# A change to a kernel

A Trainium2 kernel in Tile for eight cores. Each change is traced through the code before it is run; then its result is given, and at the end why.

## The inputs

From the reference program:

~~~python
kernel_name = 'mk_seq_preln_d1_jaxref_r4_edf942'
_drawn_inputs = setup_float32
def setup_float32(seed: int=0):
    np.random.seed(seed)
    _w = jnp.asarray
    def _L0_attn_setup():
        import jax, jax.numpy as jnp
        import numpy as np
        import math
        B, S, D = (8, 512, 256)
        def _trunc_normal(key, shape, fan_in, fan_out):
            std = math.sqrt(2.0 / (fan_in + fan_out))
            return jax.random.truncated_normal(key, -3.0, 3.0, shape, jnp.float32) * std
        key = jax.random.key(0)
        kx, kq, kk, kv, ko = jax.random.split(key, 5)
        return {'in_features': jax.random.normal(kx, (B, S, D), jnp.float32), 'Wq': _trunc_normal(kq, (D, D), D, D), 'Wk': _trunc_normal(kk, (D, D), D, D), 'Wv': _trunc_normal(kv, (D, D), D, D), 'Wo': _trunc_normal(ko, (D, D), D, D)}
    _L0_attn_in = _L0_attn_setup()
    def _L0_ffn_setup():
        import jax, jax.numpy as jnp
        import numpy as np
        E = 8
        D = 256
        H = 512
        TOP_K = 2
        key = jax.random.key(0)
        k_x, k_g, k_w1, k_w2 = jax.random.split(key, 4)
        B, S = (4, 512)
        inp = {'input': jax.random.normal(k_x, (B, S, D), dtype=jnp.float32), 'Wg': jax.random.normal(k_g, (D, E), dtype=jnp.float32) * 0.02, 'W1': jax.random.normal(k_w1, (E, D, H), dtype=jnp.float32) * 0.02, 'b1': jnp.zeros((E, H), dtype=jnp.float32), 'W2': jax.random.normal(k_w2, (E, H, D), dtype=jnp.float32) * 0.02, 'b2': jnp.zeros((E, D), dtype=jnp.float32)}
        return inp
    _L0_ffn_in = _L0_ffn_setup()
    _d = {'L0_attn_in_features': _L0_attn_in['in_features'], 'L0_attn_Wq': _L0_attn_in['Wq'], 'L0_attn_Wk': _L0_attn_in['Wk'], 'L0_attn_Wv': _L0_attn_in['Wv'], 'L0_attn_Wo': _L0_attn_in['Wo'], 'L0_ffn_Wg': _L0_ffn_in['Wg'], 'L0_ffn_W1': _L0_ffn_in['W1'], 'L0_ffn_b1': _L0_ffn_in['b1'], 'L0_ffn_W2': _L0_ffn_in['W2'], 'L0_ffn_b2': _L0_ffn_in['b2']}
    _x0 = _d['L0_attn_in_features']
    _d['L0_attn_in_features'] = jax.random.normal(jax.random.fold_in(jax.random.key(0), 1), (1, 4096, 256), dtype=_x0.dtype)
    del _x0
    return _d
def setup_float32(seed=0):
    import zlib
    import numpy as np
    out = dict(_drawn_inputs(seed))
    spreads = {'L0_ffn_b1': (0.0, 0.365), 'L0_ffn_b2': (0.0, 0.1)}
    factors = {}
    for name, (base, spread) in spreads.items():
        noise = np.random.default_rng([zlib.crc32(name.encode()), seed]).standard_normal(out[name].shape)
        drawn = base * np.exp(spread * noise) if base else spread * noise
        out[name] = jnp.asarray(drawn.astype(out[name].dtype))
    for name, factor in factors.items():
        out[name] = (out[name] * factor).astype(out[name].dtype)
    return out
def setup_inputs():
    return {k: jnp.asarray(v).astype(jnp.bfloat16) for k, v in setup_float32(0).items()}
~~~

## The kernel

This version passes the check below. Lines that stand in the diff are not repeated here, as marked.

~~~python
import contextlib
import ml_dtypes
import numpy as np
import concourse.bass as bass
import concourse.tile as tile
from concourse import mybir
BF = mybir.dt.bfloat16
F32 = mybir.dt.float32
I32 = mybir.dt.int32
U32 = mybir.dt.uint32
ACT = mybir.ActivationFunctionType
ALU = mybir.AluOpType
# ... lines 13 to 20 stand in the diff
    nc = tc.nc
    x = ins["L0_attn_in_features"][0]
# ... lines 23 to 29 stand in the diff
            np.eye(128),
            (p < np.arange(128)[None, :]).astype(np.float64),
            np.broadcast_to(np.arange(1, CAP + 1)[None, :], (128, CAP)),
            np.broadcast_to(np.arange(8)[None, :], (128, 8)),
        ],
        axis=1,
    )
    cb_tab = nc.inline_tensor(cb_np.astype(ml_dtypes.bfloat16), name="cb_tab")
    st = contextlib.ExitStack()
    with st:
# ... lines 40 to 61 stand in the diff
        iota8 = cb[:, 256 + CAP:264 + CAP]
        wg = const.tile([128, 2, 8], BF, name="wg")
        nc.scalar.dma_start(out=wg[:], in_=ins["L0_ffn_Wg"].rearrange("(t p) e -> p t e", p=128))
        b1r = const.tile([32, 128], BF, name="b1r")
        nc.scalar.dma_start(out=b1r[:], in_=ins["L0_ffn_b1"].rearrange("e (t p) -> (e t) p", p=128))
        b2 = const.tile([8, 256], BF, name="b2")
        nc.scalar.dma_start(out=b2[:], in_=ins["L0_ffn_b2"][:, :])
        w1 = const.tile([128, 8, 2, 512], BF, name="w1")
# ... lines 70 to 326 stand in the diff
~~~

## The check

Each version is built for the chip and then run in the instruction-level simulator with its race detector on. The run must end, and the outputs must be finite and agree with the reference within bounds. A version can fail by a data race, a semaphore race, a deadlock, NaN or inf, wrong values, a read of memory that it has not written, or a refusal by the build. The simulator fills memory that was never written with NaN and refuses most reads of bytes that still belong to an earlier tile. Tile gives a tile its slot at its first write; tiles of one tag take their slots in the order in which the code first writes them, while other ready work may be reordered; a deadlock over slots is found when the kernel is built.

## Change 1, to the kernel above

~~~diff
--- before.py
+++ after.py
@@ -13,8 +13,8 @@
 AX = mybir.AxisListType
 EPS = 1e-5
 SCALE = 1.0 / 16.0
-BOUND = 60.0
 CAP = 64
+MAGIC = 0x5F3759DF
 def input_shard_spec():
     return {}
 def kernel(tc, ins, outs):
@@ -23,7 +23,7 @@
     out = outs[0][0]
     pid = nc.sync.partition_id()
     p = np.arange(128)[:, None]
-    mask_np = np.stack([(p <= 8 * np.arange(16)[None, :] + c) for c in range(8)])
+    mask_np = np.stack([(8 * (p % 16) + p // 16 <= 8 * np.arange(16)[None, :] + c) for c in range(8)])
     mask_tab = nc.inline_tensor(mask_np.astype(ml_dtypes.bfloat16), name="mask_tab")
     cb_np = np.concatenate(
         [
@@ -40,22 +40,23 @@
         const = st.enter_context(tc.sbuf_pool(name="const", bufs=1))
         work = st.enter_context(tc.sbuf_pool(name="work", bufs=3))
         ptp = st.enter_context(tc.sbuf_pool(name="ptp", bufs=4))
+        hp = st.enter_context(tc.sbuf_pool(name="hp", bufs=3))
+        yp = st.enter_context(tc.sbuf_pool(name="yp", bufs=2))
         ps_s = st.enter_context(tc.psum_pool(name="ps_s", bufs=3))
         ps_o = st.enter_context(tc.psum_pool(name="ps_o", bufs=1))
         ps_t = st.enter_context(tc.psum_pool(name="ps_t", bufs=3))
         xq = const.tile([128, 4, 256], BF, name="xq")
         xqv = x.rearrange("(j p c) d -> p j c d", p=128, c=8)
-        for j in range(4):
-            nc.sync.dma_start(out=xq[:, j:j + 1].unsqueeze(2), in_=xqv[:, j:j + 1, bass.ds(pid, 1), :])
-        mask = const.tile([128, 16], BF, name="mask")
-        nc.sync.dma_start(out=mask[:], in_=mask_tab[bass.ds(pid, 1), :, :].rearrange("o p i -> (o p) i"))
+        for js in (slice(0, 1), slice(1, 4)):
+            nc.sync.dma_start(out=xq[:, js].unsqueeze(2), in_=xqv[:, js, bass.ds(pid, 1), :])
         cb = const.tile([128, 128 + 128 + CAP + 8], BF, name="cb")
+        nc.scalar.dma_start(out=cb[:], in_=cb_tab[:, :])
         wts = {}
         for n in ("Wq", "Wk", "Wv", "Wo"):
             wts[n] = const.tile([128, 2, 256], BF, name=n)
             nc.scalar.dma_start(out=wts[n][:], in_=ins["L0_attn_" + n].rearrange("(t p) d -> p t d", p=128))
-            if n == "Wk":
-                nc.scalar.dma_start(out=cb[:], in_=cb_tab[:, :])
+        mask = const.tile([128, 16], BF, name="mask")
+        nc.sync.dma_start(out=mask[:], in_=mask_tab[bass.ds(pid, 1), :, :].rearrange("o p i -> (o p) i"))
         ident = cb[:, 0:128]
         upper = cb[:, 128:256]
         iota_c = cb[:, 256:256 + CAP]
@@ -70,257 +71,275 @@
         w2 = const.tile([128, 8, 4, 256], BF, name="w2")
         w1v = ins["L0_ffn_W1"].rearrange("e (t p) h -> p e t h", p=128)
         w2v = ins["L0_ffn_W2"].rearrange("e (t p) d -> p e t d", p=128)
-        ones_b = const.tile([128, 1], BF, name="ones_b")
-        nc.gpsimd.memset(ones_b[:], 1.0)
-        mhalf = const.tile([128, 1], F32, name="mhalf")
-        nc.gpsimd.memset(mhalf[:], -0.5)
-        def ln_tile(dst, src):
-            stats = work.tile([128, 6], F32, name="stats", bufs=4)
-            mv = work.tile([128, 2], F32, name="mv", bufs=4)
-            rstd = work.tile([128, 1], F32, name="rstd", bufs=4)
-            nc.vector.bn_stats(out=stats[:], in_=src)
-            nc.vector.bn_aggr(out=mv[:], in_=stats[:])
-            nc.gpsimd.tensor_scalar(out=rstd[:], in0=mv[:, 1:2], scalar1=EPS, scalar2=None, op0=ALU.add)
-            nc.gpsimd.tensor_tensor(out=rstd[:], in0=rstd[:], in1=mhalf[:], op=ALU.pow)
-            nc.vector.tensor_scalar(out=dst, in0=src, scalar1=mv[:, 0:1], scalar2=rstd[:], op0=ALU.subtract, op1=ALU.mult)
         xnq = [const.tile([128, 256], BF, name="xnq%d" % j) for j in range(4)]
+        xnqT = [const.tile([128, 16, 2, 8], BF, name="xnqT%d" % j) for j in range(4)]
         vn = [const.tile([128, 8, 256], BF, name="vn%d" % j) for j in range(4)]
-        with tc.collective(replica_groups=[list(range(8))], shared_outs=[v[:] for v in vn], sems=4) as cc:
-            incs = []
-            for j in range(4):
-                ln_tile(xnq[j][:], xq[:, j, :])
-                incs.append(
-                    cc.remote_dma_broadcast_einops(
-                        vn[j][:], xnq[j][:], remote_sem=cc.sems[j],
-                        repeat="R (a b) d -> S (b R) a d", sizes=dict(a=8, b=16),
-                    )
-                )
-            for j in range(4):
-                cc.wait_inc(cc.sems[j], incs[j], acquire=[vn[j][:]])
+        xnT = [const.tile([128, 8, 256], BF, name="xnT%d" % j) for j in range(4)]
+        qT = [const.tile([128, 2, 256], BF, name="qT%d" % h) for h in range(2)]
+        res = [const.tile([128, 256], BF, name="res%d" % j) for j in range(4)]
+        every = [const.tile([128, 8, 256], BF, name="every%d" % j) for j in range(4)]
+        cc = st.enter_context(tc.collective(replica_groups=[list(range(8))], shared_outs=[v[:] for v in vn + xnT + every], sems=12))
+        def rsqrt(y, v, n):
+            t = work.tile([128, n], F32, name="nt%d" % n)
+            ve = work.tile([128, n], F32, name="nv%d" % n)
+            nc.vector.tensor_scalar(out=ve[:], in0=v, scalar1=EPS, scalar2=None, op0=ALU.add)
+            nc.vector.tensor_scalar(out=t[:].bitcast(I32), in0=ve[:].bitcast(I32), scalar1=1, scalar2=None, op0=ALU.arith_shift_right)
+            nc.vector.tensor_scalar(out=y.bitcast(I32), in0=t[:].bitcast(I32), scalar1=-1, scalar2=MAGIC, op0=ALU.mult, op1=ALU.add)
+            for _ in range(2):
+                nc.vector.tensor_mul(t[:], y, y)
+                nc.vector.scalar_tensor_tensor(out=t[:], in0=t[:], scalar=-0.5, in1=ve[:], op0=ALU.mult, op1=ALU.mult)
+                nc.vector.scalar_tensor_tensor(out=y, in0=t[:], scalar=1.5, in1=y, op0=ALU.add, op1=ALU.mult)
+        def ln(dst, src, js):
+            n = len(js)
+            stats = work.tile([128, n, 6], F32, name="stats%d" % n)
+            mv = work.tile([128, n, 2], F32, name="mv%d" % n)
+            rstd = work.tile([128, n], F32, name="rstd%d" % n)
+            for i, j in enumerate(js):
+                nc.vector.bn_stats(out=stats[:, i, :], in_=src(j))
+                nc.vector.bn_aggr(out=mv[:, i, :], in_=stats[:, i, :])
+            rsqrt(rstd[:], mv[:, :, 1], n)
+            for i, j in enumerate(js):
+                nc.vector.tensor_scalar(out=dst(j), in0=src(j), scalar1=mv[:, i, 0:1], scalar2=rstd[:, i:i + 1], op0=ALU.subtract, op1=ALU.mult)
+        def send_keys(j):
+            pt = ps_t.tile([128, 2, 128], BF, name="ptq", tag="t")
+            for a in range(2):
+                nc.tensor.transpose(pt[:, a, :], xnq[j][:, 128 * a:128 * a + 128], ident)
+            nc.scalar.copy(xnqT[j][:].rearrange("p b k a -> p k a b"), pt[:].rearrange("p k (a b) -> p k a b", b=16))
+            inc = cc.remote_dma_broadcast_einops(xnT[j][:], xnqT[j][:].rearrange("p b k a -> p (b k a)"), remote_sem=cc.sems[j], repeat="R p f -> S p R f")
+            cc.wait_inc(cc.sems[j], inc, acquire=[xnT[j][:]])
+            nc.vector.memset(xnq[j][:, 255:256], 1.0)
+            inc = cc.remote_dma_broadcast_einops(
+                vn[j][:], xnq[j][:], remote_sem=cc.sems[4 + j], repeat="R (a b) d -> S (R b) a d", sizes=dict(a=8, b=16)
+            )
+            cc.wait_inc(cc.sems[4 + j], inc, acquire=[vn[j][:]])
+        def query(j):
+            pt = ps_t.tile([128, 2, 128], F32, name="ptq2", tag="t")
+            for a in range(2):
+                for k in range(2):
+                    nc.tensor.matmul(pt[:, a, :], lhsT=M[:, k, 128 * a:128 * a + 128], rhs=xnqT[j][:, :, k, :].rearrange("p b a -> p a b"), start=(k == 0), stop=(k == 1))
+            nc.scalar.copy(qT[j // 2][:, :, 128 * (j % 2):128 * (j % 2) + 128], pt[:])
+        ln(lambda j: xnq[j][:], lambda j: xq[:, j, :], [0])
+        send_keys(0)
         M = const.tile([128, 2, 256], BF, name="M")
         for a in range(2):
             pt = ps_t.tile([128, 256], F32, name="pt", tag="t")
             for k in range(2):
                 nc.tensor.matmul(pt[:], lhsT=wts["Wq"][:, k, 128 * a:128 * a + 128], rhs=wts["Wk"][:, k, :], start=(k == 0), stop=(k == 1))
             nc.scalar.copy(M[:, a, :], pt[:])
-        xnqT = const.tile([128, 2, 512], BF, name="xnqT")
-        qT = const.tile([128, 2, 512], BF, name="qT")
-        for h in range(2):
-            hs = slice(256 * h, 256 * h + 256)
-            pt = ps_t.tile([128, 2, 256], BF, name="ptq", tag="t")
-            for a in range(2):
-                for j in range(2):
-                    nc.tensor.transpose(pt[:, a, 128 * j:128 * j + 128], xnq[2 * h + j][:, 128 * a:128 * a + 128], ident)
-            nc.vector.tensor_copy(xnqT[:, :, hs], pt[:])
-            pt = ps_t.tile([128, 2, 256], F32, name="ptq2", tag="t")
-            for a in range(2):
-                for k in range(2):
-                    nc.tensor.matmul(pt[:, a, :], lhsT=M[:, k, 128 * a:128 * a + 128], rhs=xnqT[:, k, hs], start=(k == 0), stop=(k == 1))
-            nc.scalar.copy(qT[:, :, hs], pt[:])
+        query(0)
+        ln(lambda j: xnq[j][:], lambda j: xq[:, j, :], [1, 2, 3])
+        for j in range(1, 4):
+            send_keys(j)
+            query(j)
         Wov = const.tile([128, 2, 257], BF, name="Wov")
         WoT = const.tile([128, 2, 256], BF, name="WoT")
         wvl = const.tile([128, 2, 1], F32, name="wvl")
         wvd = const.tile([128, 2, 256], BF, name="wvd")
-        nc.gpsimd.tensor_copy(wvl[:], wts["Wv"][:, :, 255:256])
-        for k in range(2):
-            nc.gpsimd.tensor_scalar(out=wvd[:, k, :], in0=wts["Wv"][:, k, :], scalar1=wvl[:, k, :], scalar2=None, op0=ALU.subtract)
-        ptw = ps_t.tile([128, 2, 256], BF, name="ptw", tag="t")
-        for a in range(2):
-            for b in range(2):
-                nc.tensor.transpose(ptw[:, a, 128 * b:128 * b + 128], wts["Wo"][:, b, 128 * a:128 * a + 128], ident)
-        nc.scalar.copy(WoT[:], ptw[:])
-        pt = ps_t.tile([128, 2, 256], F32, name="ptv", tag="t")
-        for a in range(2):
+        b1t = const.tile([128, 32], F32, name="b1t")
+        def make_wov():
+            nc.vector.tensor_copy(wvl[:], wts["Wv"][:, :, 255:256])
             for k in range(2):
-                nc.tensor.matmul(pt[:, a, :], lhsT=wvd[:, k, 128 * a:128 * a + 128], rhs=WoT[:, k, :], start=(k == 0), stop=(k == 1))
-        nc.scalar.copy(Wov[:, :, 0:256], pt[:])
-        nc.gpsimd.memset(Wov[:, 0, 256:257], 0.0)
-        nc.gpsimd.tensor_copy(Wov[:, 1, 256:257], ident[:, 127:128])
-        ptb = ps_t.tile([128, 32], BF, name="ptb", tag="t")
-        nc.tensor.transpose(ptb[:], b1r[:], ident[:32, :32])
-        b1t = const.tile([128, 32], F32, name="b1t")
-        nc.scalar.copy(b1t[:], ptb[:])
-        xnT = [const.tile([128, 2, 512], BF, name="xnT%d" % a) for a in range(8)]
-        def key_chunk(a):
-            pt = ps_t.tile([128, 2, 512], BF, name="ptk", tag="t")
-            for k in range(2):
-                for j in range(4):
-                    nc.tensor.transpose(pt[:, k, 128 * j:128 * j + 128], vn[a // 2][:, 4 * (a % 2) + j, 128 * k:128 * k + 128], ident)
-            ev = nc.vector.tensor_copy(xnT[a][:], pt[:])
-            if a % 2 == 1:
-                nc.gpsimd.memset(vn[a // 2][:, :, 255:256], 1.0)
-            return ev
+                nc.vector.tensor_scalar(out=wvd[:, k, :], in0=wts["Wv"][:, k, :], scalar1=wvl[:, k, :], scalar2=None, op0=ALU.subtract)
+            ptw = ps_t.tile([128, 2, 256], BF, name="ptw", tag="t")
+            for a in range(2):
+                for b in range(2):
+                    nc.tensor.transpose(ptw[:, a, 128 * b:128 * b + 128], wts["Wo"][:, b, 128 * a:128 * a + 128], ident)
+            nc.vector.tensor_copy(WoT[:], ptw[:])
+            pt = ps_t.tile([128, 2, 256], F32, name="ptv", tag="t")
+            for a in range(2):
+                for k in range(2):
+                    nc.tensor.matmul(pt[:, a, :], lhsT=wvd[:, k, 128 * a:128 * a + 128], rhs=WoT[:, k, :], start=(k == 0), stop=(k == 1))
+            nc.vector.tensor_copy(Wov[:, :, 0:256], pt[:])
+            nc.gpsimd.memset(Wov[:, 0, 256:257], 0.0)
+            nc.gpsimd.tensor_copy(Wov[:, 1, 256:257], ident[:, 127:128])
+            ptb = ps_t.tile([128, 32], BF, name="ptb", tag="t")
+            nc.tensor.transpose(ptb[:], b1r[:], ident[:32, :32])
+            nc.vector.tensor_copy(b1t[:], ptb[:])
         OT = [const.tile([128, 2, 256], BF, name="OT%d" % h) for h in range(2)]
-        def attn_pair(h, g, o):
+        o = {}
+        marks = {}
+        def qk(h, g):
             c0 = max(0, 16 * (g - 16 * h))
             diag = g >= 16 * h
+            if g == 0:
+                o[h] = [ps_o.tile([128, 256], F32, name="oacc%d" % d, tag="o%d" % d) for d in range(2)]
             s = ps_s.tile([128, 2, 256], F32, name="s")
             for gi in range(2):
-                a, b = divmod(g + gi, 4)
-                for k in range(2):
-                    nc.tensor.matmul(s[:, gi, c0:], lhsT=xnT[a][:, k, 128 * b:128 * b + 128], rhs=qT[:, k, 256 * h + c0:256 * h + 256], start=(k == 0), stop=(k == 1))
+                a, b = divmod(g + gi, 8)
+                for k in range(2):
+                    mm = nc.tensor.matmul(s[:, gi, c0:], lhsT=xnT[a][:].rearrange("p r (b f) -> p (r b) f", f=16)[:, :, 8 * k + b], rhs=qT[h][:, k, c0:], start=(k == 0), stop=(k == 1))
+                    marks.setdefault((h, g), mm)
             pT = ptp.tile([128, 2, 256], BF, name="pT")
             nc.scalar.activation(pT[:, :, c0:], s[:, :, c0:], ACT.Exp, scale=SCALE)
             if diag:
                 for gi in range(2):
                     cs = c0 + 16 * gi
                     nc.vector.tensor_mul(pT[:, gi, cs:cs + 16], pT[:, gi, cs:cs + 16], mask[:])
+            return pT
+        def pv(h, g, pT):
+            c0 = max(0, 16 * (g - 16 * h))
+            diag = g >= 16 * h
             last = 16 * h + 14
             for gi in range(2):
                 cs = c0 + (16 * gi if diag else 0)
                 for d in range(2):
-                    nc.tensor.matmul(o[d][:, cs:], lhsT=vn[(g + gi) // 8][:, (g + gi) % 8, 128 * d:128 * d + 128], rhs=pT[:, gi, cs:], start=(g + gi == 0), stop=(g == last and gi == 1))
-        x2 = [const.tile([128, 256], F32, name="x2_%d" % j) for j in range(4)]
-        xn2 = [const.tile([128, 256], BF, name="xn2_%d" % j) for j in range(4)]
-        G = [const.tile([128, 8, CAP], BF, name="G%d" % j) for j in range(4)]
-        ST = [const.tile([128, 4, 128], BF, name="ST%d" % j) for j in range(4)]
-        scT = [const.tile([8, 128], BF, name="scT%d" % j) for j in range(4)]
-        res = [const.tile([128, 256], BF, name="res%d" % j) for j in range(4)]
-        def project(j):
-            t = j % 2
-            pt = ps_t.tile([128, 257], F32, name="pj", tag="t")
-            for k in range(2):
-                nc.tensor.matmul(pt[:], lhsT=OT[j // 2][:, k, 128 * t:128 * t + 128], rhs=Wov[:, k, :], start=(k == 0), stop=(k == 1))
-            rs = work.tile([128, 1], F32, name="rs")
-            nc.vector.reciprocal(rs[:], pt[:, 256:257])
-            nc.vector.scalar_tensor_tensor(out=x2[j][:], in0=pt[:, 0:256], scalar=rs[:], in1=xq[:, j, :], op0=ALU.mult, op1=ALU.add)
-            ln_tile(xn2[j][:], x2[j][:])
-        def route(j):
-            t = j % 2
-            pt = ps_t.tile([128, 2, 128], BF, name="ptx", tag="t")
-            for k in range(2):
-                nc.tensor.transpose(pt[:, k, :], xn2[j][:, 128 * k:128 * k + 128], ident)
-            xT = work.tile([128, 2, 128], BF, name="xT")
-            nc.vector.tensor_copy(xT[:], pt[:])
-            pl = ps_t.tile([128, 8], F32, name="pl", tag="t")
-            for k in range(2):
-                nc.tensor.matmul(pl[:], lhsT=xT[:, k, :], rhs=wg[:, k, :], start=(k == 0), stop=(k == 1))
-            lg = work.tile([128, 8], F32, name="lg")
-            nc.vector.tensor_copy(lg[:], pl[:])
-            m8 = work.tile([128, 8], F32, name="m8")
-            nc.vector.max(out=m8[:], in_=lg[:])
-            i8 = work.tile([128, 8], U32, name="i8")
-            nc.vector.max_index(out=i8[:], in_max=m8[:], in_values=lg[:])
-            oh = work.tile([128, 2, 8], F32, name="oh")
-            nc.vector.tensor_tensor(out=oh[:], in0=iota8.unsqueeze(1).to_broadcast([128, 2, 8]), in1=i8[:, 0:2].unsqueeze(2).to_broadcast([128, 2, 8]), op=ALU.is_equal)
-            mk = work.tile([128, 8], BF, name="mk")
-            nc.vector.tensor_add(mk[:], oh[:, 0, :], oh[:, 1, :])
-            pp = ps_t.tile([128, 8], F32, name="pp", tag="t")
-            nc.tensor.matmul(pp[:], lhsT=upper, rhs=mk[:], start=True, stop=True)
-            z = work.tile([128, 1], F32, name="z")
-            nc.scalar.activation(z[:], m8[:, 0:1], ACT.Exp, bias=m8[:, 1:2], scale=-1.0)
-            s12 = work.tile([128, 2], F32, name="s12")
-            nc.vector.tensor_scalar(out=s12[:, 0:1], in0=z[:], scalar1=1.0, scalar2=None, op0=ALU.add)
-            nc.vector.reciprocal(s12[:, 0:1], s12[:, 0:1])
-            nc.vector.tensor_mul(s12[:, 1:2], s12[:, 0:1], z[:])
-            sc = work.tile([128, 8], F32, name="sc")
-            nc.vector.tensor_scalar(out=sc[:], in0=oh[:, 0, :], scalar1=s12[:, 0:1], scalar2=None, op0=ALU.mult)
-            scb = work.tile([128, 8], BF, name="scb")
-            nc.vector.scalar_tensor_tensor(out=scb[:], in0=oh[:, 1, :], scalar=s12[:, 1:2], in1=sc[:], op0=ALU.mult, op1=ALU.add)
-            pm = work.tile([128, 8], BF, name="pm")
-            nc.vector.scalar_tensor_tensor(out=pm[:], in0=pp[:], scalar=1.0, in1=mk[:], op0=ALU.add, op1=ALU.mult)
-            nc.vector.tensor_tensor(out=G[j][:], in0=iota_c.unsqueeze(1).to_broadcast([128, 8, CAP]), in1=pm[:].unsqueeze(2).to_broadcast([128, 8, CAP]), op=ALU.is_equal)
-            Gs = work.tile([128, 4, 2, CAP], BF, name="Gs")
-            Gv = G[j][:].rearrange("p (k u) c -> p k u c", u=2)
-            sv = scb[:].rearrange("p (k u) -> p k u", u=2)
-            for u in range(2):
-                nc.gpsimd.tensor_tensor(out=Gs[:, :, u ^ t, :], in0=Gv[:, :, u, :], in1=sv[:, :, u:u + 1].to_broadcast([128, 4, CAP]), op=ALU.mult)
-            ptS = ps_t.tile([128, 4, 128], BF, name="ptS", tag="t")
-            for k in range(4):
-                nc.tensor.transpose(ptS[:, k, :], Gs[:, k].rearrange("p u c -> p (u c)"), ident)
-            nc.scalar.copy(ST[j][:], ptS[:])
-            pts = ps_t.tile([8, 128], BF, name="pts", tag="t")
-            nc.tensor.transpose(pts[:], scb[:], ident)
-            nc.vector.tensor_copy(scT[j][:], pts[:])
+                    nc.tensor.matmul(o[h][d][:, cs:], lhsT=vn[(g + gi) // 8][:, (g + gi) % 8, 128 * d:128 * d + 128], rhs=pT[:, gi, cs:], start=(g + gi == 0), stop=(g == last and gi == 1))
+            if g == last:
+                nc.vector.tensor_copy(OT[h][:, 0, :], o[h][0][:])
+                nc.scalar.copy(OT[h][:, 1, :], o[h][1][:])
+        x2 = [const.tile([128, 2, 256], F32, name="x2_%d" % h) for h in range(2)]
+        xn2 = [const.tile([128, 2, 256], BF, name="xn2_%d" % h) for h in range(2)]
+        G = [const.tile([128, 2, 8, CAP], BF, name="G%d" % h) for h in range(2)]
+        ST = [const.tile([128, 2, 4, 128], BF, name="ST%d" % h) for h in range(2)]
+        scT = [const.tile([8, 2, 128], BF, name="scT%d" % h) for h in range(2)]
         xg = [const.tile([128, 2, 4, 4, CAP], BF, name="xg%d" % h) for h in range(2)]
-        def gather(j):
-            h, t = divmod(j, 2)
-            for k in range(2):
-                pg = ps_s.tile([128, 4, 2, CAP], F32, name="pg", tag="s")
-                nc.tensor.matmul(pg[:], lhsT=xn2[j][:, 128 * k:128 * k + 128], rhs=G[j][:], start=True, stop=True)
-                dst = xg[h][:, k, :, 0:4:3, :] if t == 0 else xg[h][:, k, :, 1:3, :]
-                (nc.vector.tensor_copy if k == 0 else nc.scalar.copy)(dst, pg[:])
-        hp = st.enter_context(tc.sbuf_pool(name="hp", bufs=3))
-        yp = st.enter_context(tc.sbuf_pool(name="yp", bufs=2))
-        def experts(h):
+        def route_stages(h):
+            v = {}
+            def project(t):
+                pt = ps_t.tile([128, 257], F32, name="pj", tag="t")
+                for k in range(2):
+                    nc.tensor.matmul(pt[:], lhsT=OT[h][:, k, 128 * t:128 * t + 128], rhs=Wov[:, k, :], start=(k == 0), stop=(k == 1))
+                rs = work.tile([128, 1], F32, name="rs")
+                nc.vector.reciprocal(rs[:], pt[:, 256:257])
+                nc.vector.scalar_tensor_tensor(out=x2[h][:, t, :], in0=pt[:, 0:256], scalar=rs[:], in1=xq[:, 2 * h + t, :], op0=ALU.mult, op1=ALU.add)
+                if t == 1:
+                    ln(lambda j: xn2[h][:, j, :], lambda j: x2[h][:, j, :], [0, 1])
+            def transposes():
+                pt = ps_t.tile([128, 2, 2, 128], BF, name="ptx", tag="t")
+                for t in range(2):
+                    for k in range(2):
+                        nc.tensor.transpose(pt[:, k, t, :], xn2[h][:, t, 128 * k:128 * k + 128], ident)
+                v["xT"] = work.tile([128, 2, 2, 128], BF, name="xT")
+                nc.vector.tensor_copy(v["xT"][:], pt[:])
+            def logits():
+                pl = ps_t.tile([128, 2, 8], F32, name="pl", tag="t")
+                for t in range(2):
+                    for k in range(2):
+                        nc.tensor.matmul(pl[:, t, :], lhsT=v["xT"][:, k, t, :], rhs=wg[:, k, :], start=(k == 0), stop=(k == 1))
+                lg = work.tile([128, 2, 8], F32, name="lg")
+                nc.vector.tensor_copy(lg[:], pl[:])
+                m8 = work.tile([128, 2, 8], F32, name="m8")
+                i8 = work.tile([128, 2, 8], U32, name="i8")
+                for t in range(2):
+                    nc.vector.max(out=m8[:, t, :], in_=lg[:, t, :])
+                    nc.vector.max_index(out=i8[:, t, :], in_max=m8[:, t, :], in_values=lg[:, t, :])
+                oh = work.tile([128, 2, 2, 8], F32, name="oh")
+                for t in range(2):
+                    nc.vector.tensor_tensor(out=oh[:, t], in0=iota8.unsqueeze(1).to_broadcast([128, 2, 8]), in1=i8[:, t, 0:2].unsqueeze(2).to_broadcast([128, 2, 8]), op=ALU.is_equal)
+                mk = work.tile([128, 2, 8], BF, name="mk")
+                nc.vector.tensor_add(mk[:], oh[:, :, 0, :], oh[:, :, 1, :])
+                v.update(m8=m8, oh=oh, mk=mk)
+            def slots():
+                pp = ps_t.tile([128, 2, 8], F32, name="pp", tag="t")
+                nc.tensor.matmul(pp[:], lhsT=upper, rhs=v["mk"][:], start=True, stop=True)
+                pm = work.tile([128, 2, 8], BF, name="pm")
+                nc.vector.scalar_tensor_tensor(out=pm[:], in0=pp[:], scalar=1.0, in1=v["mk"][:], op0=ALU.add, op1=ALU.mult)
+                for t in range(2):
+                    nc.vector.tensor_tensor(out=G[h][:, t], in0=iota_c.unsqueeze(1).to_broadcast([128, 8, CAP]), in1=pm[:, t].unsqueeze(2).to_broadcast([128, 8, CAP]), op=ALU.is_equal)
+                m8, oh = v["m8"], v["oh"]
+                dl = work.tile([128, 2], F32, name="dl")
+                nc.vector.tensor_sub(dl[:], m8[:, :, 1], m8[:, :, 0])
+                z = work.tile([128, 2], F32, name="z")
+                nc.scalar.activation(z[:], dl[:], ACT.Exp)
+                s1 = work.tile([128, 2], F32, name="s1")
+                s2 = work.tile([128, 2], F32, name="s2")
+                nc.vector.tensor_scalar(out=s1[:], in0=z[:], scalar1=1.0, scalar2=None, op0=ALU.add)
+                nc.vector.reciprocal(s1[:], s1[:])
+                nc.vector.tensor_mul(s2[:], s1[:], z[:])
+                scb = work.tile([128, 2, 8], BF, name="scb")
+                for t in range(2):
+                    sc = work.tile([128, 8], F32, name="sc")
+                    nc.vector.tensor_scalar(out=sc[:], in0=oh[:, t, 0, :], scalar1=s1[:, t:t + 1], scalar2=None, op0=ALU.mult)
+                    nc.vector.scalar_tensor_tensor(out=scb[:, t, :], in0=oh[:, t, 1, :], scalar=s2[:, t:t + 1], in1=sc[:], op0=ALU.mult, op1=ALU.add)
+                v["scb"] = scb
+                v["Gs"] = []
+                for t in range(2):
+                    Gs = work.tile([128, 4, 2, CAP], BF, name="Gs")
+                    Gv = G[h][:, t].rearrange("p (k u) c -> p k u c", u=2)
+                    sv = scb[:, t].rearrange("p (k u) -> p k u", u=2)
+                    for u in range(2):
+                        nc.gpsimd.tensor_tensor(out=Gs[:, :, u ^ t, :], in0=Gv[:, :, u, :], in1=sv[:, :, u:u + 1].to_broadcast([128, 4, CAP]), op=ALU.mult)
+                    v["Gs"].append(Gs)
+            def gather(t):
+                for k in range(2):
+                    pg = ps_s.tile([128, 4, 2, CAP], F32, name="pg", tag="s")
+                    nc.tensor.matmul(pg[:], lhsT=xn2[h][:, t, 128 * k:128 * k + 128], rhs=G[h][:, t], start=True, stop=True)
+                    dst = xg[h][:, k, :, 0:4:3, :] if t == 0 else xg[h][:, k, :, 1:3, :]
+                    (nc.vector.tensor_copy if k == 0 else nc.scalar.copy)(dst, pg[:])
+            def scatter(t):
+                ptS = ps_t.tile([128, 4, 128], BF, name="ptS", tag="t")
+                for k in range(4):
+                    nc.tensor.transpose(ptS[:, k, :], v["Gs"][t][:, k].rearrange("p u c -> p (u c)"), ident)
+                nc.scalar.copy(ST[h][:, t], ptS[:])
+                if t == 1:
+                    pts = ps_t.tile([8, 2, 128], BF, name="pts", tag="t")
+                    for i in range(2):
+                        nc.tensor.transpose(pts[:, i, :], v["scb"][:, i, :], ident)
+                    nc.vector.tensor_copy(scT[h][:], pts[:])
+            return [
+                lambda: project(0), lambda: project(1), transposes, logits, slots,
+                lambda: gather(0), lambda: gather(1), lambda: scatter(0), lambda: scatter(1),
+            ]
+        def experts(h, fill):
             po = [ps_o.tile([128, 256], F32, name="po%d" % t, tag="o%d" % t) for t in range(2)]
+            hts, Ys = {}, {}
+            def up(e):
+                k, u = divmod(e, 2)
+                ph = ps_s.tile([128, 4, 128], F32, name="ph", tag="s")
+                ht = hp.tile([128, 4, 128], BF, name="ht")
+                for m in range(4):
+                    for d in range(2):
+                        nc.tensor.matmul(ph[:, m, :], lhsT=w1[:, e, d, 128 * m:128 * m + 128], rhs=xg[h][:, d, k, 2 * u:2 * u + 2, :], start=(d == 0), stop=(d == 1))
+                for m in range(4):
+                    nc.scalar.activation(ht[:, m, :], ph[:, m, :], ACT.Relu, bias=b1t[:, 4 * e + m:4 * e + m + 1])
+                hts[e] = ht
+            def down(e):
+                k, u = divmod(e, 2)
+                if u == 0:
+                    Ys[k] = [yp.tile([128, 256], BF, name="Y%d" % t) for t in range(2)]
+                py = ps_t.tile([128, 256], F32, name="py", tag="t")
+                for m in range(4):
+                    nc.tensor.matmul(py[:], lhsT=hts[e][:, m, :], rhs=w2[:, e, m, :], start=(m == 0), stop=(m == 3))
+                nc.vector.tensor_copy(Ys[k][u][0:64, :], py[0:64, :])
+                nc.vector.tensor_copy(Ys[k][1 - u][64:128, :], py[64:128, :])
+            def combine(k):
+                for t in range(2):
+                    if k == 0:
+                        nc.tensor.matmul(po[t][:], lhsT=scT[h][:, t, :], rhs=b2[:], start=True, stop=False)
+                    nc.tensor.matmul(po[t][:], lhsT=ST[h][:, t, k, :], rhs=Ys[k][t][:], start=False, stop=(k == 3))
+            for e in range(8):
+                up(e)
+                if e in fill:
+                    for f in fill[e]:
+                        f()
+                if e > 0:
+                    down(e - 1)
+                if e > 2 and e % 2 == 1:
+                    combine((e - 3) // 2)
+            down(7)
+            combine(3)
             for t in range(2):
-                nc.tensor.matmul(po[t][:], lhsT=scT[2 * h + t][:], rhs=b2[:], start=True, stop=False)
-            for k in range(4):
-                Y = [yp.tile([128, 256], BF, name="Y%d" % t) for t in range(2)]
-                for u in range(2):
-                    e = 2 * k + u
-                    ph = ps_s.tile([128, 4, 128], F32, name="ph", tag="s")
-                    for m in range(4):
-                        for d in range(2):
-                            nc.tensor.matmul(ph[:, m, :], lhsT=w1[:, e, d, 128 * m:128 * m + 128], rhs=xg[h][:, d, k, 2 * u:2 * u + 2, :], start=(d == 0), stop=(d == 1))
-                    ht = hp.tile([128, 4, 128], BF, name="ht")
-                    for m in range(4):
-                        if m == 3:
-                            nc.vector.tensor_scalar(out=ht[:, m, :], in0=ph[:, m, :], scalar1=b1t[:, 4 * e + m:4 * e + m + 1], scalar2=0.0, op0=ALU.add, op1=ALU.max)
-                        else:
-                            nc.scalar.activation(ht[:, m, :], ph[:, m, :], ACT.Relu, bias=b1t[:, 4 * e + m:4 * e + m + 1])
-                    py = ps_t.tile([128, 256], F32, name="py", tag="t")
-                    for m in range(4):
-                        nc.tensor.matmul(py[:], lhsT=ht[:, m, :], rhs=w2[:, e, m, :], start=(m == 0), stop=(m == 3))
-                    nc.vector.tensor_copy(Y[u][0:64, :], py[0:64, :])
-                    nc.vector.tensor_copy(Y[1 - u][64:128, :], py[64:128, :])
-                for t in range(2):
-                    nc.tensor.matmul(po[t][:], lhsT=ST[2 * h + t][:, k, :], rhs=Y[t][:], start=False, stop=(k == 3))
-            for t in range(2):
-                nc.vector.tensor_add(res[2 * h + t][:], po[t][:], x2[2 * h + t][:])
-        oA = [ps_o.tile([128, 256], F32, name="oA%d" % d, tag="o%d" % d) for d in range(2)]
-        key_chunk(0)
-        key_chunk(1)
-        for g in range(0, 8, 2):
-            attn_pair(0, g, oA)
-        key_chunk(2)
-        ev = key_chunk(3)
+                j = 2 * h + t
+                nc.vector.tensor_add(res[j][:], po[t][:], x2[h][:, t, :])
+                inc = cc.remote_dma_broadcast_einops(every[j][:], res[j][:], remote_sem=cc.sems[8 + j], repeat="R p d -> S p R d")
+                cc.wait_inc(cc.sems[8 + j], inc, acquire=[every[j][:]])
+                nc.sync.dma_start(out=ov[j], in_=every[j][:])
+        ov = out.rearrange("(j p c) d -> j p c d", p=128, c=8)
+        pairs = [(0, g) for g in range(0, 16, 2)] + [(1, g) for g in range(0, 32, 2)]
+        rA = route_stages(0)
+        rB = route_stages(1)
+        hooks = {1: [make_wov], 9: rA[0:1], 10: rA[1:2], 13: rA[2:3], 14: rA[3:4], 16: rA[4:5], 18: rA[7:8], 19: rA[8:9], 20: rA[5:6], 21: rA[6:7]}
+        pts = {0: qk(*pairs[0])}
+        for i in range(len(pairs)):
+            if i + 1 < len(pairs):
+                pts[i + 1] = qk(*pairs[i + 1])
+            pv(*pairs[i], pts.pop(i))
+            for f in hooks.get(i, []):
+                f()
         for e in range(8):
-            d1 = nc.sync.dma_start(out=w1[:, e], in_=w1v[:, e])
-            if e == 0:
-                tc.add_manual_dep(d1.ins, ev.ins.name, mybir.DependencyInfo(mybir.DependencyClass.Sync, mybir.DependencyReason.DATA), reason="weights after the exchange")
-            nc.sync.dma_start(out=w2[:, e], in_=w2v[:, e])
-        for g in range(8, 16, 2):
-            attn_pair(0, g, oA)
-        nc.vector.tensor_copy(OT[0][:, 0, :], oA[0][:])
-        nc.scalar.copy(OT[0][:, 1, :], oA[1][:])
-        oB = [ps_o.tile([128, 256], F32, name="oB%d" % d, tag="o%d" % d) for d in range(2)]
-        for g in range(0, 4, 2):
-            attn_pair(1, g, oB)
-        project(0)
-        project(1)
-        for g in range(4, 16, 2):
-            attn_pair(1, g, oB)
-            if g == 6:
-                key_chunk(4)
-                key_chunk(5)
-                route(0)
-            if g == 10:
-                route(1)
-                key_chunk(6)
-                key_chunk(7)
-        for g in range(16, 32, 2):
-            attn_pair(1, g, oB)
-        nc.vector.tensor_copy(OT[1][:, 0, :], oB[0][:])
-        nc.scalar.copy(OT[1][:, 1, :], oB[1][:])
-        gather(0)
-        gather(1)
-        project(2)
-        project(3)
-        experts(0)
-        route(2)
-        route(3)
-        gather(2)
-        gather(3)
-        experts(1)
-        every = [const.tile([128, 8, 256], BF, name="every%d" % j) for j in range(4)]
-        ov = out.rearrange("(j p c) d -> j p c d", p=128, c=8)
-        with tc.collective(replica_groups=[list(range(8))], shared_outs=[v[:] for v in every], sems=4) as cc:
-            incs = [
-                cc.remote_dma_broadcast_einops(every[j][:], res[j][:], remote_sem=cc.sems[j], repeat="R p d -> S p R d")
-                for j in range(4)
-            ]
-            for j in range(4):
-                cc.wait_inc(cc.sems[j], incs[j], acquire=[every[j][:]])
-                nc.sync.dma_start(out=ov[j], in_=every[j][:])
+            for dd in (nc.sync.dma_start(out=w1[:, e], in_=w1v[:, e]), nc.sync.dma_start(out=w2[:, e], in_=w2v[:, e])):
+                tc.add_manual_dep(dd.ins, marks[(1, 8)].ins.name, mybir.DependencyInfo(mybir.DependencyClass.Sync, mybir.DependencyReason.DATA), reason="weights after the exchange")
+        experts(0, {0: rB[0:1], 1: rB[1:2], 3: rB[2:3], 4: rB[3:4], 5: rB[4:5]})
+        for f in rB[5:]:
+            f()
+        experts(1, {})
~~~

### Trace

1. The diff, hunk by hunk.
 - `BOUND` goes and `MAGIC` comes.
 - `mask_np` takes a new key order.
 - Pools `hp` and `yp` are entered earlier; xq loads as two DMAs; the cb and mask loads move.
 - `ln`/`rsqrt` use integer tricks on VectorE instead of a GpSimd pow.
 - One collective, `sems=12`, shares vn, xnT and every. `send_keys` sends transposed keys (sems 0-3), then values (4-7); results use 8-11.
 - Attention splits into `qk`/`pv`, one pair ahead. Routing becomes nine stages per half, run by hooks or `fill`. Experts are pipelined, and all Relu goes to ScalarE.
 - Every weight DMA depends on `marks[(1, 8)]`.

2. Removed names. `ones_b`, `mhalf`, `ln_tile`, `key_chunk`, `BOUND`: the new body is printed whole and reads none of them. The vn memset to 1.0 is replaced by one on the sender, `nc.vector.memset(xnq[j][:, 255:256], 1.0)`.

3. Does that memset damage the keys? The transposes read xnq[j] into pt earlier in program order, so Tile orders the memset behind them. Keys and queries use `xnqT`, copied from pt with the true column 255. The values go out after the memset. The residual uses xq. Column 255 as ones matches `wvd` (difference from column 255) and the denominator row in `Wov[:, 1, 256:257]`. Closed.

4. Does the key order agree in three places? Local row p = 16a+b on core R is token 1024j+128a+8b+R.
 - Values: `"R (a b) d -> S (R b) a d"` put it at partition 16R+b, block a.
 - Keys: pt column 16a+b goes to `xnqT[p,b,k,a]`, flat 16b+8k+a. In xnT it lies at 256R+16b+8k+a. The view `"p r (b f) -> p (r b) f"` at `8 * k + b` selects 16·(16R+b)+8k+block, so output partition is 16R+b. Same as the values.
 - Mask: P = 16R+b gives 8·(P%16)+P//16 = 8b+R, compared with 8i+c. Matches.

5. Query columns. `xnqT[j][:, :, k, :].rearrange("p b a -> p a b")` streams a outer and b inner, so column 16a+b, the local row. The rhs is [128,8,16] against an output [128,128]; the expert matmul already streams [128,2,64] into [128,128]. Half h takes j=2h, 2h+1, so `c0 = 16*(g-16h)` holds. M is written before `query(0)`.

6. Is anything read in pT unwritten? At h=0, g=14: c0=224, exp writes 224:256 for both gi; pv reads 224: for gi=0 and 240: for gi=1, masks at 224 and 240. At g=0 the start matmul covers all 256 columns. At h=1, g=0, cs=0. All covered.

7. rsqrt. The shift is on int32 bits. `mult -1, add MAGIC` then runs in fp32, since the Trainium skill's VectorE page says integers are exact only below 2^24. Near 1.6e9 the spacing is 128, so the seed's bit pattern is off by roughly 100 of 2^23, about 1e-5 relative, far below the seed's own error of a few percent. Two steps `y*(1.5-0.5*ve*y*y)` bring it to about 5e-6. The result is below 2^31. Finite and accurate.

8. PSUM. Tags: s 3 banks, t 3, o0 and o1 one each: 8. `qk(1,0)` calls tile() for o[1] before `pv(0,14)`, but the first write is in `pv(1,0)`, after the OT[0] copies. po is first written in `combine(0)`, after OT[1]. In experts(1), po follows the `res` adds. ptq2, s and ph hold groups in sequence, each finished before the next start clears bits, which the PSUM page allows. No cycle.

9. SBUF slots.
 - pT: two live of four.
 - ht: two of three.
 - Y0/Y1: at e=3 `down(2)` opens k=1 while k=0 waits for `combine(0)`: two of two. At e=5 k=2 takes the slot that combine(0) released at e=3. Tags must follow names, as bufs=1 const lists already require.
 - Gs: two from slots(0), used at hooks 18 and 19; the second half takes its two afterwards in experts(0). m8, oh, mk live from logits to slots, with three buffers. No deadlock.

10. Stage order. OT[0] at i=7, Wov at 1, project at 9 and 10, transposes 13, logits 14, slots 16, scatter 18 and 19, gather 20 and 21, all before i=23 and experts(0). b1t comes from make_wov. For half 1, project at e=0 follows OT[1]; gathers and scatters precede experts(1). The inner `pts` in scatter is local, so the pT dict survives.

11. Routing maths. pp is [128,2,8] from mk [128,2,8] with separate counts per tile, as before. z = exp(m2-m1) from `dl`. The token tiles are the same 128 rows, so CAP is used as before.

12. Collective. Could interleaved send and wait hang? Every core runs the same order: send j, wait j, send values j, wait; no send depends on a later wait. Each semaphore serves one broadcast and one wait. xnqT, xnq and res are not rewritten after their broadcasts. The ExitStack leaves cc before the pools. How the builder implements the context is not printed.

13. Weight DMAs. The depended-on matmul is the first of `qk(1,8)`, which needs only qT and xnT, neither behind the weights. No cycle. xq[:, 1:4] against `[p,3,1,256]` has matching shapes. Space hardly grows: xnT 16 KiB, as before.

14. Weighing. No fault was found. The riskiest new accesses are the strided key read from remotely written xnT, closed by `acquire=[xnT[j][:]]` and the index match of step 4, and the one long collective. The remaining risk is builder behaviour not shown. The forecast is a pass.

Verdict before the run: it passes the check (chance of passing: 80 in 100).

### Result

The version passed the check.

## Why change 1 passed

A near version was refused by the build:

~~~text
AssertionError: matmul: the stationary operand (lhsT) lowers to [[2048, 128], [256, 8], [1, 16]], which must be a [K, M] pattern with exactly one free dimension (got 3 dims including the partition dim); slice or rearrange lhsT so its free dims merge (the compiler back end: "RHS AP can only have one free dimension")
~~~

From that version to this one (the hunks that bear on the fault; one other is left out):

~~~diff
--- before.py
+++ after.py
@@ -73,7 +73,7 @@
         w2v = ins["L0_ffn_W2"].rearrange("e (t p) d -> p e t d", p=128)
         xnq = [const.tile([128, 256], BF, name="xnq%d" % j) for j in range(4)]
-        xnqT = [const.tile([128, 2, 128], BF, name="xnqT%d" % j) for j in range(4)]
+        xnqT = [const.tile([128, 16, 2, 8], BF, name="xnqT%d" % j) for j in range(4)]
         vn = [const.tile([128, 8, 256], BF, name="vn%d" % j) for j in range(4)]
-        xnT = [const.tile([128, 8, 2, 128], BF, name="xnT%d" % j) for j in range(4)]
+        xnT = [const.tile([128, 8, 256], BF, name="xnT%d" % j) for j in range(4)]
         qT = [const.tile([128, 2, 256], BF, name="qT%d" % h) for h in range(2)]
         res = [const.tile([128, 256], BF, name="res%d" % j) for j in range(4)]
@@ -105,6 +105,6 @@
             for a in range(2):
                 nc.tensor.transpose(pt[:, a, :], xnq[j][:, 128 * a:128 * a + 128], ident)
-            nc.scalar.copy(xnqT[j][:], pt[:])
-            inc = cc.remote_dma_broadcast_einops(xnT[j][:], xnqT[j][:], remote_sem=cc.sems[j], repeat="R p k l -> S p R k l")
+            nc.scalar.copy(xnqT[j][:].rearrange("p b k a -> p k a b"), pt[:].rearrange("p k (a b) -> p k a b", b=16))
+            inc = cc.remote_dma_broadcast_einops(xnT[j][:], xnqT[j][:].rearrange("p b k a -> p (b k a)"), remote_sem=cc.sems[j], repeat="R p f -> S p R f")
             cc.wait_inc(cc.sems[j], inc, acquire=[xnT[j][:]])
             nc.vector.memset(xnq[j][:, 255:256], 1.0)
@@ -168,5 +168,5 @@
                 a, b = divmod(g + gi, 8)
                 for k in range(2):
-                    mm = nc.tensor.matmul(s[:, gi, c0:], lhsT=xnT[a][:, :, k, 16 * b:16 * b + 16], rhs=qT[h][:, k, c0:], start=(k == 0), stop=(k == 1))
+                    mm = nc.tensor.matmul(s[:, gi, c0:], lhsT=xnT[a][:].rearrange("p r (b f) -> p (r b) f", f=16)[:, :, 8 * k + b], rhs=qT[h][:, k, c0:], start=(k == 0), stop=(k == 1))
                     marks.setdefault((h, g), mm)
             pT = ptp.tile([128, 2, 256], BF, name="pT")
~~~

The place most likely to break is the stationary operand of the score matmul. The near version sliced `xnT[a][:, :, k, 16 * b:16 * b + 16]` from a `[128, 8, 2, 128]` tile. That is eight cores at step 256 with sixteen keys at step 1. The message prints it as `[[2048, 128], [256, 8], [1, 16]]` and states the deciding rule: lhsT needs "exactly one free dimension". The rule comes from the message.

This version packs the sender's keys as b, k, a, so key b of core R starts at 256R + 16b. Because 256 = 16 × 16, `rearrange("p r (b f) -> p (r b) f", f=16)[:, :, 8 * k + b]` merges core and key into one run of 128 elements at step 16. The scalar copy into `xnqT` and the flat send put the bytes there.

The order also has to match the values. Output partition 16R + b is the one that `"R (a b) d -> S (R b) a d"` gives them, and `8 * (p % 16) + p // 16` in the mask decodes it. The two free dimensions of the moving operand in `query` were accepted. `acquire=[xnT[j][:]]` makes the key reads wait for the remote writes. A run on a chip: not run.

The trace in hindsight. The forecast was right. Step 4 decided it, by the addresses 16·(16R+b)+8k+block. They imply one step of 16, but no step asked whether lhsT may have two free dimensions, the near version's fault.

Step 1, "Every weight DMA depends on `marks[(1, 8)]`": only the 16 loads of `w1` and `w2` do; the `wts[n]`, `wg`, `b1r` and `b2` loads have no such dependency. The same step's "run by hooks or `fill`" misses `rB[5:]`: the gathers and scatters of the second half run in a plain loop between the two `experts` calls.

Step 13, "needs only qT and xnT": that matmul also needs a slot of tag `s`, freed by an earlier pair's exp. No user of `s` before it reads expert weights, so no cycle follows.

Step 12, "Every core runs the same order: send j, wait j": no wait is run between the sends. A `cc.wait_inc` without `block_collective=True` here only declares that the semaphore will gain a count and itself stops no engine; this core's later reads and writes of the `acquire=` buffer wait, and the next send of keys or values touches other buffers, so it is not held up.

Step 12 left the collective's implementation open and step 9 assumed tags follow names; the result settles that the build and simulator accept both here.

To carry over. When a change feeds exchanged data straight to a matmul as lhsT, write out the operand's steps and counts: its free dimensions must merge into one, and the merged order must match the values and the mask.
